# A change to a kernel

A Trainium2 kernel in raw Bass. Each change is traced through the code before it is run; then its result is given, and at the end why.

## The inputs

From the reference program:

~~~python
kernel_name = 'mk_decoder_preln_d4_seqx_r8_e8f1c8'
~~~

The reference program's inputs, by name, type and shape:

~~~text
x: float32 [4, 512, 128]
ctx_1024: float32 [4, 32, 128]
L0_attn_W_kv: float32 [128, 32]
L0_attn_g_kv: float32 [32]
L0_attn_W_kdec: float32 [32, 128]
L0_attn_W_vdec: float32 [32, 128]
L0_attn_W_q: float32 [128, 64]
L0_attn_W_qdec: float32 [64, 128]
L0_attn_W_krope: float32 [128, 512]
L0_attn_W_qrope: float32 [64, 512]
L0_attn_W_o: float32 [128, 128]
L0_xattn_Wq: float32 [128, 128]
L0_xattn_bq: float32 [128]
L0_xattn_Wk: float32 [128, 128]
L0_xattn_bk: float32 [128]
L0_xattn_Wv: float32 [128, 128]
L0_xattn_bv: float32 [128]
L0_xattn_Wo: float32 [128, 128]
L0_xattn_bo: float32 [128]
L0_ffn_rms_weight: float32 [128]
L0_ffn_gate_w: float32 [8, 128]
L0_ffn_w1: float32 [8, 448, 128]
L0_ffn_w2: float32 [8, 128, 448]
L0_ffn_w3: float32 [8, 448, 128]
L1_attn_Wq: float32 [128, 128]
L1_attn_Wk: float32 [128, 128]
L1_attn_Wv: float32 [128, 128]
L1_attn_Wo: float32 [128, 128]
L1_xattn_Wq: float32 [128, 128]
L1_xattn_bq: float32 [128]
L1_xattn_Wk: float32 [128, 128]
L1_xattn_bk: float32 [128]
L1_xattn_Wv: float32 [128, 128]
L1_xattn_bv: float32 [128]
L1_xattn_Wo: float32 [128, 128]
L1_xattn_bo: float32 [128]
L1_ffn_gate_w: float32 [128, 64]
L1_ffn_shared_gate_w: float32 [128, 1]
L1_ffn_shared_gate_up_w: float32 [128, 512]
L1_ffn_shared_down_w: float32 [256, 128]
L1_ffn_expert_gate_up_w: float32 [64, 128, 128]
L1_ffn_expert_down_w: float32 [64, 64, 128]
L2_attn_w_q: float32 [128, 128]
L2_attn_w_k: float32 [128, 128]
L2_attn_w_v: float32 [128, 128]
L2_attn_w_o: float32 [128, 128]
L2_attn_rel_emb: float32 [65, 8]
L2_ffn_gate_w: float32 [128, 8]
L2_ffn_gate_b: float32 [8]
L2_ffn_w1: float32 [8, 128, 512]
L2_ffn_b1: float32 [8, 512]
L2_ffn_w2: float32 [8, 512, 128]
L2_ffn_b2: float32 [8, 128]
L2_ffn_ws1: float32 [128, 512]
L2_ffn_bs1: float32 [512]
L2_ffn_ws2: float32 [512, 128]
L2_ffn_bs2: float32 [128]
L3_attn_wq: float32 [128, 64]
L3_attn_wk: float32 [128, 64]
L3_attn_wv: float32 [128, 64]
L3_attn_fcq_w: float32 [64, 1024]
L3_attn_fcq_b: float32 [1024]
L3_attn_fck_w: float32 [64, 1024]
L3_attn_fck_b: float32 [1024]
L3_attn_fcv_w: float32 [64, 1024]
L3_attn_fcv_b: float32 [1024]
L3_attn_fco_w: float32 [1024, 128]
L3_attn_fco_b: float32 [128]
L3_xattn_Wq: float32 [128, 128]
L3_xattn_bq: float32 [128]
L3_xattn_Wk: float32 [128, 128]
L3_xattn_bk: float32 [128]
L3_xattn_Wv: float32 [128, 128]
L3_xattn_bv: float32 [128]
L3_xattn_Wo: float32 [128, 128]
L3_xattn_bo: float32 [128]
L3_ffn_router_w: float32 [16, 128]
L3_ffn_bias: float32 [16]
L3_ffn_gate_w: float32 [16, 128, 128]
L3_ffn_up_w: float32 [16, 128, 128]
L3_ffn_down_w: float32 [16, 128, 128]
L3_ffn_sh_gate_w: float32 [128, 256]
L3_ffn_sh_up_w: float32 [128, 256]
L3_ffn_sh_down_w: float32 [256, 128]
~~~

## The kernel

This version passes the check below. Parts that the changes do not touch are left out, as marked.

~~~python
import numpy as np
import concourse.bass as bass
from concourse import mybir
from contextlib import ExitStack
F32 = mybir.dt.float32
BF16 = mybir.dt.bfloat16
F32R = mybir.dt.float32r
ALU = mybir.AluOpType
ACT = mybir.ActivationFunctionType
AX = mybir.AxisListType
B, S, D, H, M = 4, 512, 128, 16, 32
T = B * S
NC = 4
NEG = -1.0e30
class Pack:
    def __init__(self):
        self.at, self.n = {}, 0
# ... lines 18 to 20 left out
def layouts():
    L = [Pack() for _ in range(4)]
# ... lines 23 to 51 left out
    C = Pack()
# ... lines 53 to 91 left out
        for part in range(2):
# ... lines 93 to 121 left out
def pack_inputs(a):
    L, C = layouts()
# ... lines 124 to 166 left out
    b1 = np.concatenate([a["L2_ffn_b1"].reshape(32, 128), a["L2_ffn_bs1"].reshape(4, 128)], 0).T
# ... lines 168 to 200 left out
    up = np.concatenate([a["L2_ffn_w1"].transpose(1, 0, 2).reshape(128, 32, 128), a["L2_ffn_ws1"].reshape(128, 4, 128)], 1)
# ... lines 202 to 208 left out
    code = np.arange(1, T + 1)
# ... lines 210 to 217 left out
    def __init__(self, sem, step=1):
        self.sem, self.step, self.n, self.at = sem, step, 0, {}
    def up(self, key):
        self.n += self.step
        assert self.at.get(key, self.n) == self.n, key
        self.at[key] = self.n
        return self.sem, self.step
    def same(self, key):
        self.at[key] = self.n
    def __getitem__(self, key):
        return self.sem, self.at.get(key, 0)
# ... lines 229 to 236 left out
    def then_inc(self, sem, n):
        return self
class Eng:
    def __init__(self, e):
        self.e, self.seen = e, {}
    def wait_ge(self, sem, v):
        if self.e is not None and self.seen.get(sem.name, 0) < v:
            self.e.wait_ge(sem, v)
            self.seen[sem.name] = v
    def matmul(self, o, l, r, start=True, stop=True):
        return self.e.matmul(o, l, r, start=start, stop=stop) if self.e else Unwritten()
# ... lines 248 to 250 left out
    def activation(self, o, i, f, bias=0.0, scale=1.0, accum=None):
        if not self.e:
            return Unwritten()
        if accum is None:
            return self.e.activation(o, i, f, bias=bias, scale=scale)
        return self.e.activation(o, i, f, bias=bias, scale=scale, accum_out=accum)
    def tt(self, o, a, b, op):
        return self.e.tensor_tensor(o, a, b, op) if self.e else Unwritten()
# ... lines 259 to 269 left out
        return self.e.tensor_reduce(o, i, AX.X, op, negate=neg) if self.e else Unwritten()
# ... lines 271 to 274 left out
    def match(self, o, a, s, b, accum):
        if not self.e:
            return Unwritten()
        return self.e.scalar_tensor_tensor(out=o, in0=a, scalar=s, in1=b, op0=ALU.is_equal, op1=ALU.mult, accum_out=accum)
# ... lines 279 to 292 left out
    def dma_start(self, o, i):
        return self.e.dma_start(o, i) if self.e else Unwritten()
# ... lines 295 to 297 left out
    def __init__(self, items):
        self.items, self.taken, self.of, self.before = items, [], {}, {}
    def take(self, key):
        n = len(self.taken)
        self.of[key] = self.items[n % len(self.items)]
        self.before[key] = self.taken[n - len(self.items)] if n >= len(self.items) else None
        self.taken.append(key)
        return self.of[key]
    def __getitem__(self, key):
        return self.of[key]
class Banks(Slots):
    def __init__(self, items):
        super().__init__(items)
        self.last, self.out, self.turn, self.at = [None] * len(items), [False] * len(items), 0, {}
    def take(self, key):
        while self.out[self.turn % len(self.items)]:
            self.turn += 1
            assert self.turn < 100000, key
        i = self.at[key] = self.turn % len(self.items)
        self.turn += 1
        self.of[key], self.before[key], self.last[i], self.out[i] = self.items[i], self.last[i], key, True
        return self.of[key]
# ... lines 320 to 323 left out
        for what, i in order:
# ... lines 325 to 330 left out
def R(ap):
    return ap.bitcast(F32R)
def ch(c):
    return slice(c * 512, (c + 1) * 512)
def tile(c):
    return slice(c * 128, (c + 1) * 128)
class Stage:
    def __init__(self, tag):
        self.tag = tag
# ... lines 340 to 349 left out
class Kit:
    def __init__(self, nc, ins, ctx):
        self.nc, self.ins, self.ctx = nc, ins, ctx
        self.L, self.C = layouts()
        L = self.L
        self.signals = {}
        self.xT = self.sb("xT_sb", T)
        self.lnT = self.sb("lnT_sb", T)
# ... lines 358 to 369 left out
        self.banks = ctx.enter_context(nc.psum_tensor("ps", [128, 8 * 512], F32))
        self.ps = [self.banks[:, ch(i)] for i in range(8)]
        self.areas = 0
        self.summed = self.event("summed")
        self.exped = self.event("exped")
        self.made_a = self.event("made_a")
        self.maxed = self.event("maxed")
        self.made_v = self.event("made_v")
        self.made_g = self.event("made_g")
# ... lines 379 to 381 left out
    def event(self, name, step=1):
        s = self.signals[name] = Signal(self.ctx.enter_context(self.nc.semaphore("s_" + name)), step)
        return s
# ... lines 385 to 388 left out
    def cst(self, name):
        at, r, c = self.C.at[name]
        return self.wc[0:r, at:at + c]
# ... lines 392 to 394 left out
class Area:
    def __init__(self, k, *more, parts=0):
        n, k.areas = k.areas, k.areas + 1
        self.parts, self.np, self.nr = None, 0, parts
        if parts:
            with k.nc.sbuf_tensor(f"parts{n}", [128, parts], F32) as p:
                with k.nc.sbuf_tensor(f"work{n}", [128, WK - parts], F32) as w:
                    pass
            self.parts = p
        else:
            with k.nc.sbuf_tensor(f"work{n}", [128, WK], F32) as w:
                pass
        self.seg = [[w, 0, WK - parts]] + [list(x) for x in more]
    def part(self, cols):
        self.np += cols
        assert self.np <= self.nr, self.np
        return self.parts[:, self.np - cols:self.np]
    def skip(self, n):
        self.seg[0][1] = n
    def get(self, cols, rows=128):
        for x in self.seg:
            if x[1] + cols <= x[2]:
                x[1] += cols
                return x[0][0:rows, x[1] - cols:x[1]]
        raise ValueError(("no room", cols, self.seg))
    def ring(self, n, cols, rows=128):
        return Slots([self.get(cols, rows) for _ in range(n)])
    def parting(self, n, cols):
        return Slots([self.part(cols) for _ in range(n)])
class Norm(Stage):
    def __init__(self, k, tag):
        super().__init__(tag)
        self.k = k
        A = Area(k)
        self.buffers(A.get(T), A.get(16))
    def buffers(self, sq, r):
        ps = self.k.ps
        self.sq, self.r = sq, r
        self.spread, self.sums = Slots([ps[4], ps[5]]), Slots([ps[6], ps[7]])
# ... lines 434 to 501 left out
    def __init__(self, k, tag, hT, sq, r):
        Stage.__init__(self, tag)
        self.k, self.hT = k, hT
        self.buffers(sq, r)
# ... lines 506 to 537 left out
        A = Area(k)
# ... lines 539 to 541 left out
        ps = k.ps
# ... lines 543 to 546 left out
        self.order = [("query", 0)]
# ... lines 548 to 589 left out
        for what, i in self.order:
# ... lines 591 to 624 left out
        for what, i in self.order:
# ... lines 626 to 651 left out
        for what, i in self.order:
# ... lines 653 to 677 left out
        for what, i in self.order:
# ... lines 679 to 684 left out
    def __init__(self, k, tag):
        super().__init__(tag)
        self.k = k
        A = Area(k)
        self.Q, self.kT, self.Kb, self.Vb = A.get(4 * 544), A.get(128), A.get(2048), A.get(2048)
        self.cr, self.P = A.get(2048), [A.get(520) for _ in range(2)]
        self.cv, self.wk, self.e_, self.sl = A.get(520), A.get(520), A.get(512), A.get(512)
        self.wx, self.WS, self.s = A.get(544), A.get(4 * 537), A.get(32)
        self.O = [A.get(512) for _ in range(2)]
        self.Mb = [k.ps[6], k.ps[7]]
        self.Pb, self.Eb = [k.ps[1], k.ps[2], k.ps[3]], [k.ps[4], k.ps[5]]
        self.scr, self.stored = k.dram("circle", [128, 544]), k.event("circle", 16)
        self.shifts = Each(k, "shift", range(B))
# ... lines 698 to 731 left out
        X, Z = self.Pb[b % 3], self.Eb[b % 2]
# ... lines 733 to 846 left out
    def __init__(self, k, tag):
        super().__init__(tag)
        self.k = k
        A = Area(k)
        self.a = [A.get(512, rows=32) for _ in range(B)]
# ... lines 852 to 873 left out
    def __init__(self, k, tag, tabs):
        super().__init__(k, tag)
        self.tabs = tabs
        a = Area(k)
        a.skip(WK - 2048 * len(tabs))
        self.raw = [a.get(2048) for _ in tabs]
        self.picks = k.event("picks_" + tag, 16)
    def sp(self, e):
        for raw, (name, _) in zip(self.raw, self.tabs):
# ... lines 883 to 885 left out
        for raw, (name, to) in zip(self.raw, self.tabs):
            e.wait_ge(*self.picks["all"])
            e.copy(R(to), raw).then_inc(*k.made_g.up((t, name)))
class Attention(Stage):
    def __init__(self, k, tag, l, nJ, nR, by_query, causal, lag):
        super().__init__(tag)
        self.k, self.l, self.nJ, self.nR, self.by_query, self.causal, self.lag = k, l, nJ, nR, by_query, causal, lag
        self.order = []
        self.obias, self.rel = None, None
    def buffers(self, A):
        ps = self.k.ps
# ... lines 897 to 899 left out
        self.mx, self.acc = A.ring(8, 1), A.ring(3, 32)
    shared = {"wide": "scaled", "output": "added"}
# ... lines 902 to 908 left out
        order, nJ, nR = self.order, self.nJ, self.nR
        LAG, PVLAG = self.lag
        batches = [(b, r, cb) for b in range(B) for r in range(nR) for cb in range(4)]
        bg, pend, pvq, n = [], [], [], [0]
# ... lines 913 to 933 left out
        for _ in self.prepare(0, 0):
# ... lines 935 to 989 left out
        k, t, W = self.k, self.tag, 128 // self.nJ
        self.begin_pe(e)
        for what, i in self.order:
# ... lines 993 to 1045 left out
        for what, i in self.order:
# ... lines 1047 to 1075 left out
        ins = e.activation(o, i, ACT.Copy) if made is k.made_a else e.copy(o, i)
        ins.then_inc(*made.up((t, "turned", u)))
    def dve(self, e):
        k, t, nJ = self.k, self.tag, self.nJ
        self.begin_dve(e)
        turns, W = 0, 128 // self.nJ
        before = None
        for what, i in self.order:
# ... lines 1084 to 1107 left out
            elif what == "added":
                c = self.columns(i)
                x, Y = k.xT[:, c], self.Mb["output", i][:, 0:c.stop - c.start]
# ... lines 1111 to 1121 left out
        for what, i in self.order:
# ... lines 1123 to 1127 left out
class Attention2(Attention):
    def __init__(self, k):
        super().__init__(k, "attn2", 2, 4, 4, True, True, (4, 1))
        self.shared = self.shared | {"turn": "turn read", "sine": "sine read", "value": "value", "stack": "stack read", "near": "near",
                                     "weights": "weights", "near values": "near values", "near output": "near output"}
        A = Area(k, (k.fw, 0, k.FN), (k.wr[1], 2560, k.WR[1]), parts=11264)
        self.K, self.Q = A.parting(2, 2048), A.parting(1, 2048)
        self.nat = A.part(2048)
        self.Qz, self.HL = A.parting(4, 512), A.parting(2, 512)
        self.tmp, self.qf, self.kf = A.get(512), A.get(512), A.get(512)
        self.rel = Near(self, A)
        self.V = A.ring(2, 544)
        self.picks = PickNorm(k, "norm_attn2", [("nat", self.nat)])
        self.buffers(A)
        self.plan()
# ... lines 1143 to 1183 left out
    def ahead(self, batches):
# ... lines 1185 to 1210 left out
        if what in ("turn", "sine", "value", "stack", "near", "weights", "near values", "near output"):
            self.free(e, name)
            X = self.Mb[name]
        if what in ("turn", "sine"):
# ... lines 1215 to 1226 left out
        elif what in ("near", "weights", "near values", "near output"):
# ... lines 1228 to 1247 left out
        X = self.Mb["stack", i][:, :]
        ins = e.activation(o, X, ACT.Copy) if made is k.made_a else e.copy(o, X)
# ... lines 1250 to 1285 left out
        elif what in ("near", "weights", "near output"):
            self.rel.dve(e, what, i)
    def prepare_pool(self, e, what, i):
        k, t = self.k, self.tag
        if what == "halves":
            b, a = i
            o, hi, lo = self.qf if a == "q" else self.kf, self.HL[b, a, "hi"], self.HL[b, a, "lo"]
# ... lines 1293 to 1314 left out
        for what, i in self.order:
# ... lines 1316 to 1321 left out
class Near:
    def __init__(self, a, A):
        k = a.k
        self.k, self.t = k, a.tag
        self.sk = [k.dram(f"sk{i}", [128, 1024]) for i in range(2)]
        self.spd = [k.dram(f"sp{i}", [128, 1024]) for i in range(2)]
        self.skw, self.skr = [k.event(f"skw{i}", 16) for i in range(2)], [k.event(f"skr{i}", 16) for i in range(2)]
        self.spw, self.spr = [k.event(f"spw{i}", 16) for i in range(2)], [k.event(f"spr{i}", 16) for i in range(2)]
        self.cleared = k.event("cleared", 16)
        self.BT = [A.get(2560) for _ in range(2)]
        self.PW = k.wr[1][:, 0:2560]
        self.R, self.PS = A.get(512), A.ring(2, 512)
        self.eq, self.ev, self.XT, self.rT = A.get(512), A.get(512), A.get(512), A.get(128)
# ... lines 1335 to 1338 left out
        for _ in range(7):
            yield
        for what in ("weights", "near values", "near output"):
# ... lines 1342 to 1348 left out
    def span(self, qt):
        lo = 32 if qt == 0 else 0
        return lo, 128 * qt - 32 + lo, 160 - lo
    def last(self, br):
# ... lines 1353 to 1415 left out
        X = k.stages["attn2"].Mb[what, i]
# ... lines 1417 to 1431 left out
        before = (b, qt - 2) if qt > 1 else (b - 1, qt + 2)
# ... lines 1433 to 1444 left out
    def least_dve(self, e, u, qt, h, X):
        k, t = self.k, self.t
        a = k.stages["attn2"]
        lo, c, n = self.span(qt)
# ... lines 1449 to 1455 left out
    def pool(self, e, bt):
# ... lines 1457 to 1460 left out
        lo, c, n = self.span(qt)
# ... lines 1462 to 1477 left out
        before = (b, qt - 2) if qt > 1 else (b - 1, qt + 2)
# ... lines 1479 to 1491 left out
class Turned(Stage):
    def __init__(self, k, tag, l, nG, nP, causal):
        super().__init__(tag)
        self.k, self.l, self.nG, self.nP, self.causal = k, l, nG, nP, causal
        self.order = []
        self.kts = (3, 2, 1, 0) if causal else (0, 1, 2, 3)
        self.obias = None
        self.pitch = 128 // (2 * nP)
        self.single = False
        self.rest = 1
        self.fill = (0, 1)
    def buffers(self, A, nO=6, nW=6):
# ... lines 1504 to 1510 left out
    shared = {"turned": "inverse", "wide": "scaled", "output": "added"}
    def plan(self, ahead, lag=3):
        nP, order = self.nP, self.order
        groups = [(b, g) for b in range(B) for g in range(self.nG)]
        steps = 4 * nP
        units = [bg + (t, p) for bg in groups for t in range(4) for p in range(nP)]
# ... lines 1517 to 1524 left out
        while n < len(units) + steps + lag or self.running or pv:
# ... lines 1526 to 1533 left out
            if pv and pv[0][0] <= n:
                v, last = pv.pop(0)[1:]
# ... lines 1536 to 1574 left out
    def use(self, what, i, read=None):
# ... lines 1576 to 1583 left out
        for _ in range(self.rest):
# ... lines 1585 to 1621 left out
    def last(self, bg):
# ... lines 1623 to 1626 left out
    def first(self, t):
# ... lines 1628 to 1632 left out
    def pe(self, e):
        k, t, W, nH = self.k, self.tag, self.pitch, 2 * self.nP
        for what, i in self.order:
# ... lines 1636 to 1675 left out
    def both_pe(self, e, u, v):
# ... lines 1677 to 1693 left out
        for n in range(max(len(terms) for _, terms, _, _, _ in work)):
            for X, terms, mask, key, old in work:
                if n < len(terms):
                    if n == 0 and old is not None:
                        e.wait_ge(*k.exped[old])
                    last = n == len(terms) - 1 and not self.causal
# ... lines 1700 to 1723 left out
        X = self.maxima_bank(i)
# ... lines 1725 to 1732 left out
        for what, i in self.order:
# ... lines 1734 to 1765 left out
    def dve(self, e):
        k, t, at = self.k, self.tag, self.at
        self.clear_dve(e)
        before = None
        for what, i in self.order:
            if what == "both":
# ... lines 1772 to 1775 left out
                M = self.M[b, g]
# ... lines 1777 to 1783 left out
            elif what == "low maxima":
                M, n = self.M[i], 8 * self.nP
                hi, lo = view(M[:, at:], [self.pitch, n]), view(M[:, at + 1:], [self.pitch, n])
# ... lines 1787 to 1822 left out
        for what, i in self.order:
# ... lines 1824 to 1831 left out
class Eights(Turned):
    shared = Turned.shared | {"maxima": "maxima"}
    at = 24
    def stacks(self, A, nK, nQ=2):
# ... lines 1836 to 1871 left out
    def stack_pe(self, e, i, parts):
        k, t = self.k, self.tag
        X = self.pair["stack", i]
        self.free(e, ("stack", i))
        e.wait_ge(*k.made_g[self.picks.tag, "nat"])
        for n, a in enumerate("qk"):
            hi, lo = parts[a]
# ... lines 1879 to 1883 left out
        X = self.pair["stack", i]
# ... lines 1885 to 1902 left out
class Attention1(Eights):
    shared = Eights.shared | {"value": "value"}
    def __init__(self, k):
        super().__init__(k, "attn1", 1, 4, 2, False)
        A = Area(k, (k.fw, 0, k.FN), parts=10768)
        self.stacks(A, 4, 3)
        self.single, self.rest = True, 2
        self.HL = A.parting(8, 512)
        self.nat = A.part(2048)
        self.tmp, self.f = A.ring(2, 512), A.ring(2, 512)
        self.picks = PickNorm(k, "norm_attn1", [("nat", self.nat)])
        self.buffers(A)
        self.plan(1, 5)
# ... lines 1916 to 1979 left out
    def prepare_pool(self, e, what, i):
        k, t = self.k, self.tag
        if what == "rope":
            b, a = i
            o, hi, lo = self.f[i], self.HL[b, a, "hi"], self.HL[b, a, "lo"]
# ... lines 1985 to 1991 left out
class Attention0(Eights):
    shared = Eights.shared | {"kv": "kv", "norm": "norm", "query": "query", "content": "content", "value": "value"}
    def __init__(self, k):
        super().__init__(k, "attn0", 0, 4, 2, True)
        A = Area(k, (k.fw, 0, k.FN), parts=15888)
# ... lines 1997 to 2004 left out
        self.f, self.tmp, self.cf = A.ring(2, 512), A.ring(2, 512), A.ring(2, 512)
# ... lines 2006 to 2077 left out
        if what in ("kv", "norm", "query", "content", "value"):
# ... lines 2079 to 2120 left out
        if what in ("kv", "norm", "query", "content"):
# ... lines 2122 to 2157 left out
    def prepare_pool(self, e, what, i):
        k, t = self.k, self.tag
        if what == "content":
            b, a = i
            hi, lo = self.CL[b, a, "hi"], self.CL[b, a, "lo"]
# ... lines 2163 to 2167 left out
        elif what == "rope":
            b, g, a = i
            o, hi, lo = self.f[i], self.HL[b, g, a, "hi"], self.HL[b, g, a, "lo"]
# ... lines 2171 to 2179 left out
class Attention3(Turned):
    shared = {"turned": "scaled", "output": "added", "narrow": "narrow", "bias": "bias", "maxima": "maxima", "queries": "queries",
              "keys": "keys", "value": "value"}
    at = 0
    def __init__(self, k):
        super().__init__(k, "attn3", 3, 8, 1, False)
        A = Area(k, (k.fw, 0, k.FN), parts=9352)
        self.parts = {x: A.parting(4, 512) for x in ("qh", "ql", "kh", "kl")}
        self.mr, self.ones, self.ml = A.parting(2, 512), A.part(128), A.part(8)
        self.V = A.ring(2, 4096)
        self.buffers(A, 8, 6)
        self.pair, self.Mb, self.rest = Slots([k.banks[:, 0:1024]]), Banks([k.ps[2], k.ps[3], k.ps[7]]), 3
        self.sum = A.ring(2, 1024)
        self.zqk, self.zv = A.ring(2, 512), A.ring(2, 512)
        self.qb, self.obias = A.get(8), A.get(1)
        self.order.append(("bias", 0))
        self.plan(1, 5)
# ... lines 2197 to 2315 left out
        elif what in ("queries", "keys"):
# ... lines 2317 to 2329 left out
        e.activation(w, w, ACT.Copy, scale=0.125).then_inc(*k.made_a.up((t, "query weights")))
# ... lines 2331 to 2344 left out
        elif what in ("queries", "keys"):
# ... lines 2346 to 2359 left out
    def prepare_dve(self, e, what, i):
# ... lines 2361 to 2367 left out
        elif what in ("queries", "keys"):
            X, hi, lo = self.Mb[what, i], self.parts[what[0] + "h"], self.parts[what[0] + "l"]
# ... lines 2370 to 2392 left out
class Sparse(Stage):
    N = 32
    def __init__(self, k):
        super().__init__("sparse")
        self.k = k
        self.tab, self.pos = k.dram("table", [T + 1, 192]), k.dram("places", [64, T], BF16)
        self.stored = Each(k, "stored1", ("none", "table", "places", "weights"))
# ... lines 2400 to 2419 stand in the diff
    def steps(self):
        return range(self.N + 5)
    def due(self, p):
        return 0 <= p < self.N
# ... lines 2424 to 2486 left out
    def up_pe(self, e, p):
        k, t = self.k, self.tag
        e.wait_ge(*k.made_a[t, "turned", p])
        e.wait_ge(*k.made_a[t, "gate", p - 1, 1])
        e.matmul(self.bank(1), self.weights(p, 0), self.X[p % 3]).then_inc(*k.summed.up((t, "gate", p)))
        e.wait_ge(*k.made_v[t, "hidden", p - 1])
        e.matmul(self.bank(2), self.weights(p, 1), self.X[p % 3]).then_inc(*k.summed.up((t, "up", p)))
    def down_pe(self, e, p):
        k, t = self.k, self.tag
        e.wait_ge(*k.made_v[t, "hidden", p])
        e.wait_ge(*k.made_v[t, "output parts", p - 1])
        e.matmul(self.bank(3), self.F[p % 3], self.weights(p, 2)).then_inc(*k.summed.up((t, "down", p)))
    def add_pe(self, e, p, i):
# ... lines 2500 to 2506 stand in the diff
        k, t, r = self.k, self.tag, self.r
        for c in range(NC):
            e.wait_ge(*k.summed[t, "tokens", c])
            e.activation(view(r.rows[:, 768 * c:], [192, 4], [1, 128]), view(k.ps[4 + c % 2][:, :], [128, 4], [1, 128]), ACT.Copy
                         ).then_inc(*k.made_a.up((t, "tokens", c)))
        r.exp_act(e)
        for c in range(NC):
            e.wait_ge(*k.summed[t, "shared gate", c])
            e.activation(self.gate[:, ch(c)], k.ps[4 + c % 2][:, :], ACT.Sigmoid).then_inc(*k.made_a.up((t, "shared gate", c)))
# ... lines 2516 to 2524 left out
    def act(self, e):
        k, t = self.k, self.tag
        self.begin_act(e)
        for n in self.steps():
# ... lines 2529 to 2545 left out
            if self.due(n - 2):
                p = n - 2
                e.wait_ge(*k.summed[t, "gate", p])
                e.wait_ge(*k.made_v[t, "hidden", p - 3])
                e.wait_ge(*k.made_v[t, "apart", p % 3])
                for h in range(2):
                    r = slice(64 * h, 64 * h + 64)
                    e.activation(self.S[p % 3][r, r], self.bank(1)[r, r], ACT.Silu).then_inc(*k.made_a.up((t, "gate", p, h)))
    def match_dve(self, e, p):
        k, t = self.k, self.tag
        e.wait_ge(*self.spread[p % 3][p])
        e.wait_ge(*self.coded["in"])
# ... lines 2558 to 2564 stand in the diff
        for i in range(3):
            e.memset(self.S[i], 0.0).then_inc(*k.made_v.up((t, "apart", i)))
        for n in self.steps():
            if self.due(n):
                self.match_dve(e, n)
                e.wait_ge(*k.made_v[t, "matched", n])
                e.wait_ge(*self.fetched[n % 4][n - 4])
                e.copy(self.at[n % 4], self.acc[n % 4]).then_inc(*k.made_v.up((t, "token", n)))
# ... lines 2573 to 2621 left out
    def sp(self, e):
        k, t, r = self.k, self.tag, self.r
        code = k.ins["code"]
        rows = lambda a, n: bass.AP(self.tab.tensor, 192 + a, [[192, 128], [192 * 128, 16], [1, n]])
        e.dma_start(self.code, bass.AP(code.tensor, 0, [[0, 128], [1, T]])).then_inc(*self.coded.up("in"))
        e.wait_ge(*k.made_g[t, "no token"])
        e.dma_start(self.tab[0:1, :], self.none).then_inc(*self.stored.up("none"))
        e.wait_ge(*k.made_a[t, "tokens", NC - 1])
        e.dma_start(rows(0, 128), view(r.rows, [192, 16], [1, 128])).then_inc(*self.stored.up("table"))
        e.wait_ge(*k.made_v[r.tag, "weights"])
        e.dma_start(rows(128, 64), view(r.rows[:, 128:], [192, 16], [1, 64])).then_inc(*self.stored.up("weights"))
        e.wait_ge(*k.made_a[t, "rows", NC - 1])
        e.dma_start(self.pos[:, :], self.places).then_inc(*self.stored.up("places"))
        e.wait_ge(*self.stored["places"])
        for p in range(self.N):
            e.wait_ge(*k.made_v[t, "matched", p - 3])
            for h in range(2):
                e.dma_start(self.B[p % 3][64 * h:64 * h + 64, :], bass.AP(self.pos.tensor, (2 * p + h) * T, [[0, 64], [1, T]])
                            ).then_inc(*self.spread[p % 3].up(p if h else (p, 0)))
        e.wait_ge(*k.made_v[t, "matched", self.N - 1])
        e.dma_start(self.inverse, bass.AP(code.tensor, T, [[0, 128], [1, T]])).then_inc(*self.coded.up("inverse"))
BIG = 3e38
class Routing(Stage):
    def __init__(self, k, tag, l, A1, x, E, wT):
        super().__init__(tag)
        self.k, self.l, self.x, self.E, self.wT = k, l, x, E, wT
        self.Mb = [k.ps[6], k.ps[7]]
        self.steps = 0
        self.lg, self.w, self.sel = A1.get(16 * E), A1.get(16 * E), A1.get(16 * E)
        self.st = A1.get(32 + 128)
        self.gate = None
        self.bias = None
# ... lines 2654 to 2702 left out
    def __init__(self, k, A, x):
        self.W = A.ring(2, T)
        super().__init__(k, "route0", 0, A, x, 8, self.W.items[1])
        self.t1, self.t2 = self.W.items[0][:, 0:1024], self.W.items[0][:, 1024:2048]
# ... lines 2707 to 2711 left out
class Routing2(Routing):
    def __init__(self, k, A, x):
        super().__init__(k, "route2", 2, A, x, 8, A.get(T, 8))
        self.W = A.ring(2, T)
        self.t1, self.t2 = A.get(1024), A.get(1024)
        self.bias = k.wt(2, "gateb")
    def choose_dve(self, e):
        self.shift_dve(e)
        self.rank_dve(e, self.sel, self.lg, 8, 2, self.t1, self.t2)
        e.wait_ge(*self.k.exped[self.tag, "w"])
        self.norm_dve(e, (self.tag, "weights"))
class Routing1(Routing):
    def __init__(self, k, A1, rows):
        super().__init__(k, "route1", 1, A1, k.lnT, 64, None)
        self.er, self.rows = A1.get(1024), rows
        self.mbf = A1.get(512).bitcast(BF16)
# ... lines 2728 to 2749 left out
    def choose_dve(self, e):
# ... lines 2751 to 2764 left out
        for h in range(2):
            c = ch(h)
            e.wait_ge(*k.summed[t, "places", h])
            self.step(e, e.stt(self.lg[:, c], self.Mb[h][:, :], 64.5, self.sel[:, c], ALU.is_lt, ALU.mult))
            self.step(e, e.tt(self.er[:, c], self.lg[:, c], self.Mb[h][:, :], ALU.mult), (t, "taken", h))
    def dve(self, e):
        k, t, E = self.k, self.tag, self.E
        self.steps = 0
        for n in range(2):
# ... lines 2774 to 2786 stand in the diff
        super().__init__(k, "route3", 3, A, x, 16, self.W.items[1])
        self.s, self.gs, self.gq, self.pm = A.get(256), A.get(64), A.get(64), A.get(64)
        self.t1, self.t2 = A.get(256), A.get(256)
    def act(self, e):
# ... lines 2791 to 2793 left out
    def choose_dve(self, e):
# ... lines 2795 to 2799 left out
        first = True
        for i in range(4):
            for j in range(i + 1, 4):
# ... lines 2803 to 2805 left out
                first = False
# ... lines 2807 to 2817 left out
        self.step(e, e.tt(self.sel, self.t1, s, ALU.not_equal))
        self.step(e, e.tt(self.w, self.lg, self.sel, ALU.mult))
        self.step(e, e.reduce(st[:, 0:16], self.v3(self.w), ALU.add))
        self.step(e, e.ts(st[:, 0:16], st[:, 0:16], 1e-20, ALU.add))
# ... lines 2822 to 2839 stand in the diff
        fill = [(u, c) for u in list(shared) + list(range(ahead)) for c in range(NC)]
        main = [(u, c) for u in range(ahead, len(units)) if u not in shared for c in range(NC)]
        self.shared, self.ahead, self.filled, self.main = list(shared), ahead, fill, main
        self.last = fill[-1]
        self.group, groups = {}, []
        for u in range(len(units)):
            if units[u] is not None:
                if not groups or groups[-1] != units[u]:
                    groups.append(units[u])
                    self.W.take(len(groups) - 1)
# ... lines 2850 to 2855 stand in the diff
        pend = []
        for i, uc in enumerate(fill):
            if 0 <= i - rows_at < NC:
                self.order.append(("rows", 0, i - rows_at))
            self.order.append(("fill", *uc))
            if uc[0] in self.shared:
# ... lines 2862 to 2865 left out
        first, pend = [uc for uc in fill if uc[0] not in self.shared], []
        self.first = list(first)
        for i, (u, c) in enumerate(main):
            if c == 1 and n.index(u) + 2 < len(n):
                self.order.append(("part", n[n.index(u) + 2], 0))
            for uc in first[:4]:
# ... lines 2872 to 2880 stand in the diff
        for what, u, c in self.order:
            if what in ("fill", "up"):
                self.G.take((u, c))
                self.S.take((u, c))
                if gated:
                    (self.U0 if what == "fill" else self.U).take((u, c))
# ... lines 2887 to 2899 stand in the diff
        if r.bias is not None:
            e.matmul(bank[:, 0:16 * E], k.cst("ones")[0:1, :], view(r.bias, [0, 16], [1, E]), stop=False)
        for i in range(16):
            ins = e.matmul(bank[:, i * E:i * E + E], self.x[:, tile(i)], k.wt(self.l, "gate"), start=r.bias is None,
                           stop=r.bias is None or i == 15)
# ... lines 2905 to 2913 left out
    def fill_pe(self, e, u, c):
# ... lines 2915 to 2917 left out
        e.wait_ge(*k.made_a[t, "hidden", self.G.before[uc]])
        e.matmul(self.G[uc][:, :], self.weights(u, 0), self.x[:, ch(c)]).then_inc(*k.summed.up((t, "gate", u, c)))
        if self.gated:
            e.wait_ge(*k.made_a[t, "copied", self.U0.before[uc]])
            e.matmul(self.U0[uc][:, :], self.weights(u, 1), self.x[:, ch(c)]).then_inc(*k.summed.up((t, "up", u, c)))
    def up_pe(self, e, u, c):
        k, t = self.k, self.tag
# ... lines 2925 to 2941 stand in the diff
            e.wait_ge(*k.made_g[t, "product", uc])
        elif uc in self.filled:
# ... lines 2944 to 2950 stand in the diff
        k = self.k
        for what, u, c in self.order:
            if what == "logits":
# ... lines 2954 to 2966 left out
    def hidden_act(self, e, u, c):
# ... lines 2968 to 2977 left out
        e.activation(self.S[uc], self.G[uc][:, :], self.fn, bias=b).then_inc(*k.made_a.up((t, "hidden", uc)))
    def copied_act(self, e, u, c):
# ... lines 2980 to 2982 left out
        if self.F.before[uc] is not None:
            e.wait_ge(*k.summed[(t, "down") + self.F.before[uc]])
        e.activation(self.F[uc], self.U0[uc][:, :], ACT.Copy).then_inc(*k.made_a.up((t, "copied", uc)))
    def act(self, e):
# ... lines 2987 to 2998 stand in the diff
                self.route.act(e)
            elif what == "fill":
                self.hidden_act(e, u, c)
                if self.gated:
# ... lines 3003 to 3011 stand in the diff
        for what, u, c in self.order:
            uc = (u, c)
            if what == "part":
# ... lines 3015 to 3020 stand in the diff
                self.route.row_dve(e, c)
            elif what == "up" and self.gated:
                e.wait_ge(*k.made_g[t, "weighed", uc])
                e.wait_ge(*k.summed[t, "up", u, c])
                if self.F.before[uc] is not None:
                    e.wait_ge(*k.summed[(t, "down") + self.F.before[uc]])
                e.tt(self.F[uc], self.S[uc], self.U[uc][:, :], ALU.mult).then_inc(*k.made_v.up((t, "product", uc)))
        for c in range(NC):
            x = k.xT[:, ch(c)]
            e.wait_ge(*k.summed[t, "down", self.downs[-1][0], c])
            if self.l == 2:
                e.stt(x, k.ps[c][:, :], k.wt(2, "bs2"), x, ALU.add, ALU.add).then_inc(*k.made_v.up((t, "output", c)))
            else:
                if self.l == 0:
                    e.wait_ge(*k.made_g[t, "sum", c])
# ... lines 3036 to 3062 stand in the diff
            for i, r in enumerate(rows):
                e.dma_start(self.W[g][i * c:i * c + c, :], bass.AP(self.scr.tensor, r * T, [[0, c], [1, T]])
                            ).then_inc(*self.spread[g % 2].up(g if i == len(rows) - 1 else (g, i)))
def ffn_stages(k, l):
# ... lines 3067 to 3073 stand in the diff
        before.append(RootMean(k, "root_mean", hT, r.W.items[1], A.get(16)))
        units = []
        for p in range(4):
            units += [[2 * p]] * 3 + [[2 * p, 2 * p + 1]] + [[2 * p + 1]] * 3
# ... lines 3078 to 3084 stand in the diff
    def __init__(self, k):
        super().__init__("shared")
        self.k = k
    def dve(self, e):
        k = self.k
        for o, i in ((k.cmb, k.cm[:, :]), (k.idb, k.cst("id")), (k.trib, k.cst("tri")), (k.oneb, k.cst("ones"))):
            e.copy(o[:, :], i)
def build(nc, ins, out, dbg=None):
    ctx = ExitStack()
    k = Kit(nc, ins, ctx)
    stored = k.event("stored", 16)
# ... lines 3096 to 3099 left out
    parts = [[Shared(k), a0.picks, a0], [Norm(k, "norm_cross0"), Cross(k, "cross0", 0, True)], ffn_stages(k, 0),
# ... lines 3101 to 3162 left out
    with nc.Block() as block:
        @block.tensor
        def _(e):
            pe(Eng(e))
        @block.scalar
        def _(e):
            act(Eng(e))
        @block.vector
        def _(e):
            dve(Eng(e))
        @block.gpsimd
        def _(e):
            pool(Eng(e))
        @block.sync
        def _(e):
# ... lines 3178 to 3190 left out
~~~

## The check

Each version is built for the chip and then run in the instruction-level simulator with its race detector on. The run must end, and the outputs must be finite and agree with the reference within bounds. A version can fail by a data race, a semaphore race, a deadlock, NaN or inf, wrong values, a read of memory that it has not written, or a refusal by the build. The simulator fills memory that was never written with NaN and refuses most reads of bytes that still belong to an earlier tile.

## Change 1, to the kernel above

~~~diff
--- before.py
+++ after.py
@@ -2400,20 +2400,20 @@
         self.coded = Each(k, "coded", ("in", "inverse"))
         self.spread = [k.event(f"places{i}", 16) for i in range(3)]
         self.fetched = [k.event(f"fetched{i}", 16) for i in range(4)]
-        A, A1 = Area(k, parts=5 * T + 3 * 256), Area(k)
+        A, A1 = Area(k, parts=6 * T + 3 * 256), Area(k)
         rows = A.get(16 * 192)
         self.r = Routing1(k, A1, rows)
         self.SS, self.SU, self.SF = [[A1.get(512) for _ in range(n)] for n in (2, 2, 4)]
         self.places = A1.get(T // 2, 64).bitcast(BF16)
         self.gate = k.wr[1][:, 0:T]
         self.none = A.get(192, 1)
-        self.C, self.Y = [A.part(T) for _ in range(5)], [A.part(256) for _ in range(3)]
+        self.C, self.Y = [A.part(T) for _ in range(6)], [A.part(256) for _ in range(3)]
         self.inverse = A.get(T)
         self.tmp = A.get(1024)
         self.B = [x.bitcast(BF16) for x in (self.inverse[:, 0:1024], self.inverse[:, 1024:2048], self.tmp)]
         self.code = A.get(T)
-        self.G = [A.get(192) for _ in range(4)]
-        self.X, self.S, self.F = [[A.get(128) for _ in range(3)] for _ in range(3)]
+        self.G = [rows[:, 192 * i:192 * i + 192] for i in range(4)]
+        self.X, self.S, self.F = [[rows[:, 768 + 384 * j + 128 * i:896 + 384 * j + 128 * i] for i in range(3)] for j in range(3)]
         self.acc = [A.get(1) for _ in range(4)]
         self.at = [A.get(1).bitcast(mybir.dt.uint32) for _ in range(4)]
         self.w = [A.get(1) for _ in range(4)]
@@ -2500,7 +2500,7 @@
         k, t = self.k, self.tag
         e.wait_ge(*k.made_v[t, "output parts", p])
         for c in range(NC):
-            ins = e.matmul(k.ps[c][:, :], R(self.Y[p % 3][:, tile(i)]), R(self.C[p % 5][:, ch(c)]),
+            ins = e.matmul(k.ps[c][:, :], R(self.Y[p % 3][:, tile(i)]), R(self.C[p % 6][:, ch(c)]),
                            start=False, stop=p == self.N - 1 and i == 1)
         ins.then_inc(*k.summed.up((t, "added", p, i)))
     def begin_act(self, e):
@@ -2558,7 +2558,7 @@
         if p > 1:
             e.wait_ge(*k.summed[t, "shared down", NC - 1])
         e.wait_ge(*k.summed[t, "added", p - 5, 1])
-        e.match(R(self.C[p % 5]), self.B[p % 3], k.cst("place"), self.code, self.acc[p % 4]).then_inc(*k.made_v.up((t, "matched", p)))
+        e.match(R(self.C[p % 6]), self.B[p % 3], k.cst("place"), self.code, self.acc[p % 4]).then_inc(*k.made_v.up((t, "matched", p)))
     def dve(self, e):
         k, t = self.k, self.tag
         self.r.dve(e)
@@ -2774,13 +2774,6 @@
             e.wait_ge(*k.summed[t, "logits", n])
             self.step(e, e.copy(self.lg[:, ch(n)], self.Mb[n][:, :]), (t, "logits", n))
         self.choose_dve(e)
-class Each:
-    def __init__(self, k, tag, names):
-        self.of = {n: k.event(f"{tag}_{n}", 16) for n in names}
-    def up(self, name):
-        return self.of[name].up(name)
-    def __getitem__(self, name):
-        return self.of[name][name]
 class Routing3(Routing):
     def __init__(self, k, A, x):
         self.W = A.ring(2, T)
@@ -2822,18 +2815,28 @@
         self.step(e, e.reciprocal(st[:, 16:32], st[:, 0:16]))
         self.step(e, e.tt(self.v3(self.w), self.v3(self.w), self.b3(st[:, 16:32]), ALU.mult))
         self.step(e, e.ts(self.w, self.w, 2.5, ALU.mult), (t, "weights"))
+class Each:
+    def __init__(self, k, tag, names):
+        self.of = {n: k.event(f"{tag}_{n}", 16) for n in names}
+    def up(self, name):
+        return self.of[name].up(name)
+    def __getitem__(self, name):
+        return self.of[name][name]
 class Experts(Stage):
-    def __init__(self, k, l, A, route, x, hidden, units, shared, ahead, rows_at, fn, gated, bias=None):
+    def __init__(self, k, l, A, route, x, hidden, units, shared, ahead, rows_at, fn, gated, bias=None, split=0):
         super().__init__(f"experts{l}")
         self.k, self.l, self.x, self.route, self.units, self.fn, self.gated, self.bias = k, l, x, route, units, fn, gated, bias
         self.wT = route.wT
         self.w = 3 if gated else 2
         self.W = route.W
         self.spread = [k.event(f"spread{l}_{i}", 16) for i in range(2)]
+        self.first_spread = Each(k, f"first{l}", range(NC))
         self.stored = k.event(f"stored{l}", 16)
         self.scr = k.dram(f"w{l}", [16, T])
         self.S, self.F = A.ring(4 if gated else 6, 512), A.ring(hidden, 512) if gated else None
-        self.H = A.parting(3, 256 * (self.w - 1))
+        self.m = 128 * (self.w if split else self.w - 1)
+        self.split = split
+        self.H, self.A = A.parting(4 if split else 3, 2 * self.m), A.parting(split, 1024)
         self.G = Slots([k.ps[i] for i in ([4, 5] if gated else [4, 5, 6])])
         self.U0, self.U = Slots([k.ps[6]]), Slots([k.ps[6], k.ps[7]])
         self.xh, self.xl = A.part(T), A.part(T)
@@ -2850,6 +2853,9 @@
                 self.group[u] = len(groups) - 1
         self.groups = groups
         n = sorted({u for u, c in main})
+        self.parted = [uc for uc in main if split and uc[1] % 2]
+        for uc in self.parted:
+            self.A.take(uc)
         self.order = [("part", u, 0) for u in n[:2]] + [("logits", 0, 0)]
         for u in n:
             self.H.take(u)
@@ -2872,9 +2878,12 @@
                 self.order.append(("weigh", *uc))
                 pend.append(first.pop(0))
             self.order.append(("up", u, c))
+            if i > 1 and main[i - 2] in self.parted:
+                self.order.append(("parts", *main[i - 2]))
             pend.append((u, c))
-            while len(pend) > 2:
+            while len(pend) > (4 if split else 2):
                 self.order.append(("down", *pend.pop(0)))
+        self.order += [("parts", *uc) for uc in main[-2:] if uc in self.parted]
         self.order += [("down", *uc) for uc in pend]
         self.downs = [(u, c) for what, u, c in self.order if what == "down"]
         self.last_of = {self.group[u]: (u, c) for what, u, c in self.order if what == "weigh" or what == "up"}
@@ -2887,13 +2896,12 @@
                     self.F.take((u, c))
     def weights(self, u, i):
         return self.k.fw[:, (u * self.w + i) * 128:(u * self.w + i) * 128 + 128]
-    def three(self, e, o, u, i, c):
-        h, n = self.H[u], 128 * (self.w - 1)
+    def three(self, e, o, u, i, hi, lo, start=True, stop=True):
+        h, n = self.H[u], self.m
         wh, wl = R(h[:, i * 128:i * 128 + 128]), R(h[:, n + i * 128:n + i * 128 + 128])
-        hi, lo = R(self.xh[:, ch(c)]), R(self.xl[:, ch(c)])
-        e.matmul(o, wh, hi, start=True, stop=False)
-        e.matmul(o, wh, lo, start=False, stop=False)
-        return e.matmul(o, wl, hi, start=False, stop=True)
+        e.matmul(o, wh, R(hi), start=start, stop=False)
+        e.matmul(o, wh, R(lo), start=False, stop=False)
+        return e.matmul(o, wl, R(hi), start=False, stop=stop)
     def logits_pe(self, e):
         k, r = self.k, self.route
         bank, E = r.Mb[1], r.E
@@ -2925,17 +2933,24 @@
         uc = (u, c)
         e.wait_ge(*k.made_v[t, "part", u])
         e.wait_ge(*k.made_a[t, "hidden", self.G.before[uc]])
-        self.three(e, self.G[uc][:, :], u, 0, c).then_inc(*k.summed.up((t, "gate", u, c)))
+        self.three(e, self.G[uc][:, :], u, 0, self.xh[:, ch(c)], self.xl[:, ch(c)]).then_inc(*k.summed.up((t, "gate", u, c)))
         if self.gated:
             if self.U.before[uc] is not None:
                 e.wait_ge(*k.made_v[t, "product", self.U.before[uc]])
             else:
                 e.wait_ge(*k.made_a[t, "copied", self.last])
                 e.wait_ge(*k.made_v[self.route.tag, "rows", NC - 1])
-            self.three(e, self.U[uc][:, :], u, 1, c).then_inc(*k.summed.up((t, "up", u, c)))
+            self.three(e, self.U[uc][:, :], u, 1, self.xh[:, ch(c)], self.xl[:, ch(c)]).then_inc(*k.summed.up((t, "up", u, c)))
     def down_pe(self, e, u, c):
         k, t = self.k, self.tag
         uc = (u, c)
+        first, last = u == self.downs[0][0], u == self.downs[-1][0]
+        if uc in self.parted:
+            a = self.A[uc]
+            e.wait_ge(*k.made_v[t, "parts", uc])
+            self.three(e, k.ps[c][:, :], u, self.w - 1, a[:, 0:512], a[:, 512:1024], first, last
+                       ).then_inc(*k.summed.up((t, "down", u, c)))
+            return
         if not self.gated:
             e.wait_ge(*(k.made_a[t, "hidden", uc] if u in self.shared else k.made_g[t, "weighed", uc]))
         elif u in self.shared:
@@ -2944,7 +2959,6 @@
             e.wait_ge(*k.made_g[t, "weighed", uc])
         else:
             e.wait_ge(*k.made_v[t, "product", uc])
-        first, last = u == self.downs[0][0], u == self.downs[-1][0]
         e.matmul(k.ps[c][:, :], self.weights(u, self.w - 1), (self.F if self.gated else self.S)[uc], start=first, stop=last
                  ).then_inc(*k.summed.up((t, "down", u, c)))
     def pe(self, e):
@@ -2987,12 +3001,12 @@
         k, t = self.k, self.tag
         for c in range(NC):
             e.activation(R(self.xh[:, ch(c)]), self.x[:, ch(c)], ACT.Copy).then_inc(*k.made_a.up((t, "upper", c)))
-        m = 128 * (self.w - 1)
+        m = self.m
         for what, u, c in self.order:
             if what == "part":
                 e.wait_ge(*k.ffn[self.l]["in"])
                 if self.H.before[u] is not None:
-                    e.wait_ge(*k.summed[t, "up" if self.gated else "gate", self.H.before[u], NC - 1])
+                    e.wait_ge(*k.summed[t, "down" if self.split else "up" if self.gated else "gate", self.H.before[u], NC - 1])
                 e.activation(R(self.H[u][:, 0:m]), k.fw[:, u * self.w * 128:u * self.w * 128 + m], ACT.Copy
                              ).then_inc(*k.made_a.up((t, "part", u)))
             elif what == "logits":
@@ -3003,9 +3017,15 @@
                     self.copied_act(e, u, c)
             elif what == "up":
                 self.hidden_act(e, u, c)
+            elif what == "parts":
+                a = self.A[u, c]
+                e.wait_ge(*(k.made_v[t, "product", (u, c)] if self.gated else k.made_g[t, "weighed", (u, c)]))
+                if self.A.before[u, c] is not None:
+                    e.wait_ge(*k.summed[(t, "down") + self.A.before[u, c]])
+                e.activation(R(a[:, 0:512]), (self.F if self.gated else self.S)[u, c], ACT.Copy).then_inc(*k.made_a.up((t, "parts", (u, c))))
     def dve(self, e):
         k, t = self.k, self.tag
-        m = 128 * (self.w - 1)
+        m = self.m
         for c in range(NC):
             e.wait_ge(*k.made_a[t, "upper", c])
             e.tt(R(self.xl[:, ch(c)]), self.x[:, ch(c)], self.xh[:, ch(c)], ALU.subtract).then_inc(*k.made_v.up((t, "lower", c)))
@@ -3015,6 +3035,11 @@
                 e.wait_ge(*k.made_a[t, "part", u])
                 e.tt(R(self.H[u][:, m:2 * m]), k.fw[:, u * self.w * 128:u * self.w * 128 + m], self.H[u][:, 0:m], ALU.subtract
                      ).then_inc(*k.made_v.up((t, "part", u)))
+            elif what == "parts":
+                a = self.A[uc]
+                e.wait_ge(*k.made_a[t, "parts", uc])
+                e.tt(R(a[:, 512:1024]), (self.F if self.gated else self.S)[uc], a[:, 0:512], ALU.subtract
+                     ).then_inc(*k.made_v.up((t, "parts", uc)))
             elif what == "logits":
                 self.route.logits_dve(e)
             elif what == "rows":
@@ -3036,27 +3061,32 @@
                 e.tt(x, x, k.ps[c][:, :], ALU.add).then_inc(*k.made_v.up((t, "output", c)))
     def pool(self, e):
         k, t = self.k, self.tag
-        for uc in self.filled if self.gated else ():
-            e.wait_ge(*k.made_a[t, "copied", uc])
-            e.tt(self.F[uc], self.F[uc], self.S[uc], ALU.mult).then_inc(*k.made_g.up((t, "product", uc)))
         if self.l == 0:
             for c in range(NC):
                 x = k.xT[:, ch(c)]
                 e.tt(x, x, k.lnT[:, ch(c)], ALU.add).then_inc(*k.made_g.up((t, "sum", c)))
+        for uc in self.filled if self.gated else ():
+            e.wait_ge(*k.made_a[t, "copied", uc])
+            e.tt(self.F[uc], self.F[uc], self.S[uc], ALU.mult).then_inc(*k.made_g.up((t, "product", uc)))
         for what, u, c in self.order:
             if what in ("weigh", "up"):
                 g = self.group[u]
                 s = (self.F if what == "weigh" else self.S)[u, c]
                 e.wait_ge(*(k.made_g[t, "product", (u, c)] if what == "weigh" else k.made_a[t, "hidden", (u, c)]))
-                e.wait_ge(*self.spread[g % 2][g])
+                e.wait_ge(*(self.spread[g % 2][g] if g else self.first_spread[c]))
                 e.tt(s, s, self.W[g][:, ch(c)], ALU.mult).then_inc(*k.made_g.up((t, "weighed", (u, c))))
     def sp(self, e):
         k, t = self.k, self.tag
         self.route.store_sp(e, self.scr, self.stored, self.route.E)
         e.wait_ge(*self.stored["rows"])
         for g, rows in enumerate(self.groups):
+            if g == 0:
+                for c in range(NC):
+                    e.dma_start(self.W[g][:, ch(c)], bass.AP(self.scr.tensor, rows[0] * T + 512 * c, [[0, 128], [1, 512]])
+                                ).then_inc(*self.first_spread.up(c))
+                continue
             if g == 1:
-                e.wait_ge(*self.spread[0][0])
+                e.wait_ge(*self.first_spread[NC - 1])
             if self.W.before[g] is not None:
                 e.wait_ge(*k.made_g[t, "weighed", self.last_of[self.W.before[g]]])
             c = 128 // len(rows)
@@ -3067,7 +3097,7 @@
     before = [Norm(k, f"norm_ffn{l}")]
     if l == 1:
         return before + [Sparse(k)]
-    A = Area(k, parts=2 * T + 3 * (256 if l == 2 else 512))
+    A = Area(k, parts=2 * T + (4 * 512 + 3 * 1024 if l == 2 else 3 * 512))
     if l == 0:
         hT = A.get(T)
         r = Routing0(k, A, hT)
@@ -3078,7 +3108,7 @@
         return before + [Experts(k, 0, A, r, hT, 14, units, [], 3, 7, ACT.Silu, True)]
     if l == 2:
         units = [[u // 4] for u in range(32)] + [None] * 4
-        return before + [Experts(k, 2, A, Routing2(k, A, k.lnT), k.lnT, 0, units, range(32, 36), 0, 9, ACT.Gelu, False, "b1")]
+        return before + [Experts(k, 2, A, Routing2(k, A, k.lnT), k.lnT, 0, units, range(32, 36), 0, 9, ACT.Gelu, False, "b1", 3)]
     units = [[e] for e in range(16)] + [None] * 2
     return before + [Experts(k, 3, A, Routing3(k, A, k.lnT), k.lnT, 11, units, range(16, 18), 2, 10, ACT.Silu, True)]
 class Shared(Stage):
~~~

### Trace

1. The hunks in order.
 - `Sparse.__init__`: `parts` 5T+768 to 6T+768 columns, `C` 5 to 6 slots; `G`, `X`, `S`, `F` become slices of `rows`.
 - `add_pe`, `match_dve`: index `p % 5` to `p % 6`; the wait on `"added", p - 5` stays.
 - `Each` moves down the module.
 - `Experts.__init__`: `split`, semaphores `first_spread`, `self.m`, four `H` slots if split, ring `A` of 1024 columns.
 - The order lists: `"parts"` entries two units after their `"up"`; down lag 2 to 4 if split.
 - `three`, `up_pe`, `down_pe`: explicit hi/lo operands; a three-term down product for odd `c`.
 - `act`, `dve`: `m`, the `H` reuse wait, the `"parts"` work.
 - `pool`: the l = 0 sum moves ahead of the products; group 0 waits per `c`.
 - `sp`: group 0 goes out as four DMAs.
 - `ffn_stages`: parts sizes, and split 3 for l = 2.

2. The `C` ring. `self.C[p % 6]` was last used by p-6. `match_dve` waits for `"added", p - 5, 1`, and the `add_pe` entries run in increasing p on PE, whose matmuls complete in program order. For p = 6, slot 0 was read by p = 0, while the wait asks for p = 1. For p = 31, slot 1 was read by p = 25, and the wait asks for 26. Reader and writer both use `% 6`, so the ring closes.

3. Do `C` and `Y` meet the aliased `A1` at new places? `A1` has no parts and starts where the parts of `A` start. The printed gets are lg, w, sel 3 x 1024, st 160, er 1024, mbf 512, SS/SU/SF 8 x 512 and places 1024, up to column 9888. `C[5]` is at 10240 to 12288 and `Y` at 12288 to 13056, beyond every printed `A1` buffer. `C[0]` to `C[4]` keep their columns. Work space in `A` loses 2048 columns and saves 768 + 1152 = 1920, so the growth is 128 columns, 512 bytes. `WK` is left out, so the total cannot be formed.

4. Bounds of the new slices. `rows` has 3072 columns. `G` takes 0 to 768. With j = 0, 1, 2, `X` takes 768 to 1152, `S` 1152 to 1536, and `F` 1536 to 1920. All are inside and mutually disjoint. The contents of `rows` are another matter.

5. Who uses columns 1152 to 1536 of `rows`? ACT writes `view(r.rows[:, 768 * c:], [192, 4], [1, 128])`. Blocks 6 and 7 (6 x 192 = 1152) hold tokens and, at offset 128, weights. SP reads them with `e.dma_start(rows(0, 128), view(r.rows, [192, 16], [1, 128]))` after `"tokens", NC - 1`. It reads them again with `e.dma_start(rows(128, 64), view(r.rows[:, 128:], [192, 16], [1, 64]))` after `k.made_v[r.tag, "weights"]`. Completion is signalled on `stored["table"]` and `stored["weights"]`.

6. Who writes there next? In `Sparse.dve`, straight after `self.r.dve(e)` stands `e.memset(self.S[i], 0.0)` for i = 0 to 2, on columns 1152-1280, 1280-1408 and 1408-1536. No line stands between the call and the memset: the diff context ends with `self.r.dve(e)`, and the next printed line is the `for`. Does anything make VectorE wait for the two loads of the table from `rows`?

7. The tail of `r.dve` is `choose_dve`, whose printed end waits for `k.summed[t, "places", h]` and writes `lg` and `er`. That wait is on PE, not on a DMA. `Routing1` receives `k`, `A1` and `rows`, not the `stored` object of Sparse. Lines 2751 to 2764, where the weights are made, are left out. The weights DMA waits for a VectorE result, and the printed path from that result to the memset carries no wait on `stored["weights"]`. The queue's program order on VectorE says nothing about SP's DMA having read its source: the Trainium skill's DMA page makes the completion semaphore the ordering an author has. So the memset and the DMA read share bytes, with nothing printed between them.

8. Could a later wait cover it? `"apart"` gates ACT's write of `S` after the memset, not before it. `stored["places"]` is waited on by SP itself. The `fetched` reads of the table follow the stores but touch `G`, columns 0 to 768; the pool lines that issue them are left out. `X` and `F` depend on fetched tokens. Only `S` is written before any fetch. With its own buffer, as before the diff, the memset needed no such wait. In time the memset may also land before the read and put zeros in tokens 6 and 7 of each partition, but the missing order stands regardless of timing.

9. The l = 0 sum on Pool. `e.tt(x, x, k.lnT[:, ch(c)], ALU.add)` has no wait of its own. Before, the `"copied"` waits preceded it: copied follows PE's use of `hT`, and so follows the norm that produced its inputs. Now it is the first Pool instruction of the stage. Is `lnT` ready? Lines 434 to 501 hold the norm's bodies and are left out, so whether Pool itself waits there cannot be told. This is a second possible unordered access; the finding does not rest on it.

10. The split of l = 2. w is 2, so `m` = 256, `H` is 4 x 512 = 2048 columns, `A` is 3 x 1024, and xh/xl are 2T: exactly the new parts sum. For the down product i = 1: wh is columns 128-256 and wl 384-512, inside 512. ACT copies 0 to 256 of the unit's `fw`, both weights.

11. Rings under the new lag. At main trip i, `up i` is issued, then parts for i-2, and downs up to i-4. An `A` slot for i-2 needs the down of i-8, already issued. `S` has 6 slots, so `up i` needs the down of i-6, issued at trip i-2. The `H` part for unit u+2, placed at c = 1 of u, waits for the down of unit u-2 at c = 3, that is main index i-6, also issued. At the end two parts entries are appended before the leftover downs. No cycle appears.

12. Parts data flow. ACT waits for `"weighed"`, writes hi through `R(...)`; VectorE waits on ACT's key and writes lo; PE waits on `made_v` `"parts"`. Reuse of `S` waits on the down, which follows both readers. `uc` is set at the head of the VectorE loop. Operands are SBUF tiles legal on those engines. This closes.

13. `first_spread`. Four DMAs each own a semaphore, reaching 16; Pool waits on `first_spread[c]` for the chunk it multiplies. For g = 1, SP waits only for chunk 3, but writes a different `W` slot. For g = 2, `W.before` leads to the last weighed entry of group 0, after Pool waited for all chunks. `Each` is resolved at run time, so its move is harmless. Twelve semaphores are added; the total in use cannot be formed.

14. Weighing. The expert split traces clean. The memset of `S`, now over source bytes of the table and weights DMAs, has no printed wait on their completion, on any schedule; the l = 0 sum is a weaker suspicion of the same kind. The forecast is a failure by unordered accesses to SBUF. Wrong values would be only a consequence of the same fault, and the hidden part of `choose_dve` leaves a small chance otherwise.

Verdict before the run: it fails with a data race (chance of passing: 10 in 100).

### Result

The version failed with a data race.

~~~text
RaceCondition: Single-core race (core 0)
WRITE(work17) without proper synchronization with prior op READ(work17) that updates s_stored1_table to 16, but this WRITE only waited on s_stored1_table >= 0. The prior op is SDMA packets on HWDGE queue of SP (qSPDynamicHW) engines 0,1,2,3,4,5,6,7,8,9,10,11,12,13,14,15 (#39 on engine 0).
Prior Instruction I-28446 :  SP DMACopy wait:S[s_made_a]>=367 out=[dt.float32@scr_table_set+192:[[192, 128], [24576, 16], [1, 128]]] in=[dt.float32@work17_set:[[8704, 128], [192, 16], [1, 128]]] queue=qSPDynamicHW mode=Copy oob_is_err=True cce_op=AluOpType.bypass single_packet=False ant_dge_precooked=True  update:S[s_stored1_table]+=16
Current Instruction I-22207 : DVE Memset wait:S[s_made_v]>=653 out=[dt.float32@work17_set+1152:[[8704, 128], [1, 128]]] mode=Const constant=0  update:S[s_made_v]++1
~~~

## Trying a fix

Steps 5 to 7 found this: I-22207 is the `memset` of `S[0]` at `work17` column 1152; I-28446 is SP's table DMA, still reading `rows`, and `s_stored1_table` is waited at 0, not 16. VectorE must wait for both stores, `"table"` and `"weights"`.

~~~diff
--- before.py
+++ after.py
@@ -2563,4 +2563,6 @@
         k, t = self.k, self.tag
         self.r.dve(e)
+        e.wait_ge(*self.stored["table"])
+        e.wait_ge(*self.stored["weights"])
         for i in range(3):
             e.memset(self.S[i], 0.0).then_inc(*k.made_v.up((t, "apart", i)))
~~~

Both reads of `rows` now finish before any `S` slot is cleared. The stores need ACT's tokens, Pool's `"no token"` and the route's weights, the last likely made inside `self.r.dve(e)`, so no cycle is expected. No space or semaphore is added. `G` is likely guarded by the table's own stores, and `X` and `F` follow fetched tokens. Left-out pool lines and the l = 0 sum remain the risk; a pass is likely. Chance of passing: 86 in 100.

The patched version passed the check.

The run confirms that the two waits remove the reported race and bring no deadlock; the patched version was not run on a chip. They cure the fault by holding the three memsets back until both stores have completed. The try's words "still reading `rows`" say more than the message, which shows a missing order and not that the read was under way; it names the table store alone, and the wait on `"weights"` rests on the printed columns. The cause says "VectorE must wait for both stores"; `S` outside `rows` would do too, though that needs 384 columns and only 308 of 8704 are free. The reasons given for `G`, `X`, `F` and the route's weights were guesses at left-out lines.

## Why change 1 failed

The rule that decides the case is on the Trainium skill's DMA page: the order that an author has after a DMA is its completion semaphore. A DMA's source bytes are therefore not free for a compute engine's write until that write is ordered after the DMA's read, for example by a wait on that semaphore or on something ordered after the read. Before the change `S` had its own `A.get(128)` buffers, so the memset touched no source bytes and needed no such wait. A chip could store zeros instead of tokens (not run).

The trace in hindsight. Steps 5 to 8 decided it.

False, step 11: "two parts entries are appended before the leftover downs". `main[-2:]` is (31, 2) and (31, 3), and `self.parted` holds only odd `c`, so one is appended. The finding of no cycle is unaffected. Step 1's "two units after their `"up"`" is also wrong: `main[i - 2]` lies two `(u, c)` entries back, which is half a unit.

Step 7 rested on lines 2751 to 2764, left out; the message settles the doubt for the table store. Step 8 rested on unseen fetch lines for `X` and `F`, whose places in `rows` the patched version keeps and the check accepts. The moved l = 0 sum that step 9 doubted also stands unchanged there, so the simulator accepts it; on a chip it is not run. The rings and split of steps 10 to 13 remain too.

To carry over. When scratch buffers are folded into a buffer that a DMA reads as source, find the later compute-engine writes to each folded slice, initial memsets included, and require each to be ordered after the DMA's read, for example by a wait on its completion semaphore or on something ordered after that read.
